# A change to a kernel

A Trainium2 kernel in raw Bass. Each change is traced through the code before it is run; then its result is given, and at the end why.

## The inputs

From the reference program:

~~~python
kernel_name = 'mk_adj_preln_d4_adj_r2_7baa1c'
~~~

The reference program's inputs, by name, type and shape:

~~~text
x: float32 [128, 64, 384]
adj: float32 [128, 64, 64]
L0_gnn_W_left: float32 [2, 384, 384]
L0_gnn_W_right: float32 [2, 384, 384]
L0_gnn_W_lin: float32 [2, 384, 384]
L0_gnn_b_lin: float32 [2, 384]
L0_gnn_ln_a: float32 [2, 384]
L0_gnn_ln_b: float32 [2, 384]
L1_gnn_Wq: float32 [384, 384]
L1_gnn_bq: float32 [384]
L1_gnn_Wk: float32 [384, 384]
L1_gnn_bk: float32 [384]
L1_gnn_Wv: float32 [384, 384]
L1_gnn_bv: float32 [384]
L1_gnn_beta: float32 []
L2_gnn_Wl: float32 [2, 384, 384]
L2_gnn_bl: float32 [2, 384]
L2_gnn_Ws: float32 [2, 384, 384]
L2_gnn_bs: float32 [2, 384]
L2_gnn_Wr: float32 [2, 384, 384]
L2_gnn_br: float32 [2, 384]
L2_gnn_ln_w: float32 [2, 384]
L2_gnn_ln_b: float32 [2, 384]
L3_gnn_Wq: float32 [384, 384]
L3_gnn_Wk: float32 [384, 384]
L3_gnn_Wv: float32 [384, 384]
L3_gnn_bv: float32 [384]
L3_gnn_Wo: float32 [384, 384]
L3_gnn_bo: float32 [384]
~~~

## The kernel

This version passes the check below. Parts that the changes do not touch are left out, as marked.

~~~python
import itertools
from contextlib import ExitStack
import numpy as np
import concourse.bass as bass
from concourse import mybir
F32 = mybir.dt.float32
F32R = mybir.dt.float32r
ALU = mybir.AluOpType
ACT = mybir.ActivationFunctionType
AX = mybir.AxisListType
P = 128
S = 64
H = 384
C = H // P
B = 128
T = 4
GT = T * P
NG = B * S // GT
HEADS = 12
HD = H // HEADS
HC = P // HD
PAIRS = HEADS // 2
LOOP = NG // 2 - 1
LEAD = 32
TEMPER = float(np.sqrt(H))
SCALE1 = 1.0 / float(np.sqrt(np.float32(HD)))
SCALE3 = H ** -0.5
UNBIAS = float(np.sqrt(H / (H - 1.0)))
MASKED = -9000000000000000.0
LN_EPS = 1e-5
(V_L0B0, V_L0B1, V_L0A0, V_L0A1, V_L0N0, V_L0N1, V_BQ, V_BK, V_BV, V_BL0, V_BL1, V_BS0, V_BS1, V_BR0, V_BR1,
 V_G0, V_G1, V_N0, V_N1, V_BV3, V_BO3) = range(21)
K_ID, K_SIDE, K_TRI = range(3)
PHASES = [
# ... lines 35 to 46 left out
COLS = [r for ph in PHASES for r in ph["cols"]]
class Group:
    def __init__(self, n, turn, p, lead=False):
        self.n, self.turn, self.p, self.lead = n, turn, p, lead
    def __add__(self, d):
        return Group(self.n, self.turn, self.p + d)
    @property
    def par(self):
        return self.p % 2
    @property
    def index(self):
        return self.turn * 2 + self.p
    @property
    def slot(self):
        return ((self.turn + self.p // 2) % 2) * 2 + self.p % 2
    @property
    def kind(self):
        return PHASES[self.n]["kind"]
    @property
    def third(self):
        return self.kind == "att3"
    @property
    def att(self):
        return self.kind.startswith("att")
    @property
    def norm(self):
        return PHASES[self.n]["norm"]
    @property
    def second(self):
        return PHASES[self.n]["second"]
class Steps:
    def __init__(self, sem):
        self.sem, self.per, self.base = sem, [], [LEAD]
    def at(self, g, k):
        per = self.per[g.n]
        return g.turn * (2 * per) + (g.p * per + k + 1 + self.base[g.n])
    def add_phase(self, per):
        self.per.append(per)
        self.base.append(self.base[-1] + NG * per)
class Loads:
    def __init__(self, sems):
        self.sems, self.base = sems, [1]
    def sem(self, g):
        return self.sems[g.par]
    def at(self, g):
        return g.turn * 16 + 16 * (g.p // 2 + 1 + self.base[g.n])
    def add_phase(self, used):
        self.base.append(self.base[-1] + (NG // 2 if used else 0))
def graph_layers(nc, x_in, adj, adj_q, adj_t, w_all, v_all, v_cols, beta, masks, x_mid, z_mid, out):
    x_view = [t.rearrange("(g t p) f -> g p t f", p=P, t=T) for t in (x_in, x_mid, z_mid, out)]
# ... lines 97 to 100 left out
    with ExitStack() as ctx:
        def sb(name, shape, dt=F32):
            return ctx.enter_context(nc.sbuf_tensor(name, shape, dt))
        def sem(name):
            return ctx.enter_context(nc.semaphore(name))
# ... lines 106 to 111 left out
        halfs = sb("halfs", [P, 2, T])
        x_ring = sb("x_ring", [P, 4, T, H])
        z_sb = sb("z_sb", [P, T, H])
        def f32r(first, *shape):
            view = fast[:, first:first + int(np.prod(shape))]
            names = "abcde"[:len(shape)]
            return view.rearrange(f"p ({' '.join(names)}) -> p {' '.join(names)}", **dict(zip(names, shape)))
        WM, HM = C * H, C * (GT + S)
# ... lines 120 to 133 left out
        v_x = sb("v_x", [P, T, 2, PAIRS, 2 * HD + 2])
        ROOM = 12352
        room = sb("room", [P, ROOM])
        psum = ctx.enter_context(nc.psum_tensor("psum", [P, 8, 512], F32))
        pp = [psum[:, b, :] for b in (0, 1)]
        s_bank, tp, ob = psum[:, 2:6, 0:C * S], psum[:, 6, 0:H], psum[:, 7, :]
        at = [0]
        SMALL_ATT = 4 * C * GT + 2 * HEADS * S + PAIRS * P + 2 * H + 16
        UPPER = SMALL_ATT + 8 * HEADS + 16
        SMALL = UPPER + T * H + 3 * T * S + 2 * T * S
        def take(*shape):
            n = int(np.prod(shape))
            view = room[:, at[0]:at[0] + n]
            at[0] += n
            assert at[0] <= ROOM, at[0]
            names = "abcde"[:len(shape)]
            if len(shape) == 1:
                return view
            return view.rearrange(f"p ({' '.join(names)}) -> p {' '.join(names)}",
                                  **dict(zip(names, shape)))
# ... lines 154 to 157 left out
        o_n = take(2, H)
        at[0] = SMALL_ATT
        mx, am, sums, rinv = (take(2, HEADS) for _ in range(4))
        at[0] = 0
        h_full = take(2, C, GT)
        n_T = take(C, T, 2, 2, S)
        lin = take(T, H + 1)
        y4 = take(T, H)
        at[0] = UPPER
        sides = take(T, 2, S)
        v_sb = take(T, 2, S)
        ut, et = take(T, S), take(T, S)
        d_k = take(T, S)
        at[0] = SMALL
        bstat4, bmv4 = take(T, 6), take(T, 2)
        root4, rden4, den4, scl4, nscl4 = (take(T) for _ in range(5))
        at[0] = 2 * C * GT
        lin_l = take(T, H)
        lin_s = take(T, H)
        c4 = take(T, H)
        y4c = c4
        at[0] = UPPER
        lin_r = take(T, H)
        es, dm, dj = take(T, S), take(T, S), take(T, S)
        d_x2 = take(2, T, S)
        at[0] = SMALL
        bstat4c, bmv4c = take(T, 6), take(T, 2)
        nmax4 = take(T)
        nms4, esum4, dsum4, diag4 = (take(2, T) for _ in range(4))
        rden4c, rsq4, vv4, scl4c, nscl4c = (take(T) for _ in range(5))
        lin3 = (lin_l, lin_s, lin_r)
        names = ("bn ag ve rstd nb z relu hi lo pp evac_t evac_n s stt mxr absr sub ex sm ri n0 tp pt av o "
                 "olo y xr xb bm bm2 aup alt t1 t2 t3 um nm dd dg dT dT2 cx cc bs ba rp rr vv sq dn rc nbb z1 m1 m2 m3 th mu ninth fs di").split()
        st = {n: Steps(sem(f"{n}_done")) for n in names}
        ld = {n: Loads([sem(f"{n}_even"), sem(f"{n}_odd")]) for n in "x_in z_in adj_in adj_in2 stored".split()}
        settled = sem("settled")
        boot, mask_in, par_in = sem("boot"), sem("mask_in"), sem("par_in")
        col_in, w_split = sem("col_in"), sem("w_split")
        w_in = [sem("w_in_even"), sem("w_in_odd")]
        v_set = sem("v_set")
        blocks_set = sem("blocks_set")
        init_done = sem("init_done")
        A = {n: s.at for n, s in st.items()}
        def done(ins, name):
            return ins.then_inc(st[name].sem, 1)
        def after(eng, name, g, k):
            eng.wait_ge(st[name].sem, A[name](g, k))
        def settle(eng):
            eng.sem_inc(settled, 1)
        def steps_of(ph):
            kind = ph["kind"]
            used = "th hi lo pp evac_n s ex tp " + {
                "gnn": "relu evac_t aup mu t3 dT cx bs ba rp sq dn rc nbb z1 ",
                "gcn": "relu ninth fs um nm dd dg sm di dT cx cc bs ba rp rr vv sq nbb z1 ",
                "att1": "evac_t stt mxr sub ri pt av o xr bm bm2 ",
                "att3": "evac_t stt mxr absr sub sm rc ri n0 pt av o olo y xb xr ",
            }[kind]
            used += "" if ph["norm"] else "bn ag ve rstd nb z "
            used += "m1 m2 xr " if ph["second"] else ""
            used = [name for name in used.split() if kind != "gnn" or name != "tp"]
            whole = "ve rstd nb bm bm2 " + {"gnn": "s mu t3 ex dT rp sq dn rc nbb",
                                            "gcn": "ninth s nm um dd dg sm di tp rp rr vv sq nbb"}.get(kind, "")
            per = {name: 0 if name not in used else C if name in ("relu", "hi", "lo", "th") else
                   1 if name in whole.split() else T for name in st}
# ... lines 222 to 231 left out
        for ph in PHASES:
            for name, per in steps_of(ph).items():
                st[name].add_phase(per)
            for name, loads in ld.items():
                loads.add_phase(bool(ph["norm"]) if name == "z_in" else ph["kind"] == "gnn" if name == "adj_in2" else True)
        def result_of(G):
            return "z1" if PHASES[G.n]["first"] else "xr"
        def sweep(eng, n, body, cross=None):
            for turn in range(LOOP):
                for p in (0, 1):
                    g = Group(n, turn, p)
                    body(g, g + 1, g + 2)
            g, h = Group(n, LOOP, 0), Group(n, LOOP, 1)
            if n + 1 == len(PHASES):
                body(g, h, None)
                body(h, None, None)
            else:
                lead = Group(n + 1, 0, 0, lead=True)
                body(g, h, lead)
                (cross or body)(h, lead, lead + 1)
        def rows(G):
            return rows_all[:, 0:5] if G.n % 2 == 0 else rows_all[:, 5:8]
        def w_slot(G, m):
            return (0, 1, 2)[m] if G.n % 2 == 0 else (3, 4, 5, 0)[m]
        def emptied(eng, X, c):
            after(eng, "lo" if X.att else "relu", X, c)
        def bank_of(G, slot):
            return pp[(G.p + 1 + slot) % 2]
        def turn_bank(F, c):
            slot = {"gnn": H_SLOT, "gcn": GH_SLOT, "att1": A1H_SLOT, "att3": A3H_SLOT}[F.kind][c]
            return bank_of(F, slot)
        T_SLOT, N_SLOT, H_SLOT = (0, 1, 2, 3, 4, 5), (6, 10, 11, 12), (7, 8, 9)
        def slot_of(j):
            return T_SLOT[j] if j < 2 * C else N_SLOT[j - 2 * C]
        A1_SLOT, A1H_SLOT = (0, 1, 2, 3, 4, 5, 7, 9, 11, 12), (6, 8, 10)
        A3_SLOT, A3H_SLOT, Y_SLOT = (0, 1, 2, 3, 5, 6, 8, 11, 13, 15), (7, 10, 12), (4, 9, 14, 16)
        def heads(u):
            return u.rearrange("p (i e d) -> p i e d", e=2, d=HD)
        G_SLOT, GH_SLOT = (0, 1, 2, 3, 4, 5, 6, 7, 11, 12, 13, 14), (8, 9, 10)
        def par_total(n):
            return 16 * sum(len(p["rows"]) for p in PHASES[:n + 1])
        def w_total(n):
            return sum(len(p["mats"]) for p in PHASES[:n + 1])
        block = ctx.enter_context(nc.Block())
        @block.sync
        def _(sp):
            def load_x(g, index):
                src = x_view[0 if g.n < 2 else 1]
                sp.wait_ge(ld["stored"].sem(g), ld["stored"].at(g + -4))
                sp.dma_start(x_ring[:, bass.ds(g.slot, 1)].rearrange("p a t f -> p (a t) f"),
                             src[bass.ds(index, 1)].rearrange("a p t f -> p (a t) f")).then_inc(
                                 ld["x_in"].sem(g), 16)
            def load_z(g, index):
                after(sp, "th", g + -1, C - 1)
                sp.dma_start(z_sb[:], x_view[2][bass.ds(index, 1)].rearrange("a p t f -> p (a t) f")).then_inc(
                    ld["z_in"].sem(g), 16)
            def load_adj(g, index):
                view = adjq_view if g.kind == "gnn" else adjc_view
                sp.dma_start(adjc[:, g.par], view[bass.ds(index, 1)].rearrange(
                    "a p t k -> p (a t) k")).then_inc(ld["adj_in"].sem(g), 16)
                if g.kind == "gnn":
                    sp.dma_start(biasc[:, g.par], adjt_view[bass.ds(index, 1)].rearrange(
                        "a p t q -> p (a t) q")).then_inc(ld["adj_in2"].sem(g), 16)
            def load_w(n, m):
                k = w_total(n - 1) + m
                if k >= 2:
                    sp.wait_ge(w_split, 2 * (k - 1))
                sp.dma_start(w_raw[:, k % 2], w_view[PHASES[n]["mats"][m]]).then_inc(w_in[k % 2], 16)
            def load_rows(n):
                for i, r in enumerate(PHASES[n]["rows"]):
                    sp.dma_start(rows(Group(n, 0, 0))[:, i], v_all[r:r + 1, :].to_broadcast([P, H])).then_inc(par_in, 16)
            def store(g):
                after(sp, result_of(g), g, T - 1)
                dst = x_view[2] if PHASES[g.n]["first"] else x_view[3] if g.n == len(PHASES) - 1 else x_view[1]
                sp.dma_start(dst[bass.ds(g.index, 1)].rearrange("a p t f -> p (a t) f"),
                             x_ring[:, bass.ds(g.slot, 1)].rearrange("p a t f -> p (a t) f")).then_inc(
                                 ld["stored"].sem(g), 16)
            def body(g, X, Z):
                if X and X.norm:
                    load_z(X, X.index)
                store(g)
                if X:
                    load_adj(X, X.index)
                if Z:
                    load_x(Z, Z.index)
            sp.wait_ge(boot, 1)
            sp.dma_start(x_ring[:, 0], x_view[0][0]).then_inc(ld["x_in"].sem(Group(0, 0, 0)), 16)
            sp.dma_start(mask[:], masks.rearrange("m p f -> p m f")).then_inc(mask_in, 16)
            sp.dma_start(beta_sb[:], beta.to_broadcast([P, 1])).then_inc(mask_in, 16)
            load_w(0, 0)
            load_w(0, 1)
            sp.wait_ge(init_done, 1)
            load_x(Group(0, 0, 1), 1)
            load_w(0, 2)
            for i, r in enumerate(COLS):
                sp.dma_start(cols_all[:, i], v_cols[r]).then_inc(col_in, 16)
            load_rows(0)
            for p in (0, 1):
                load_adj(Group(0, 0, p), p)
            for p in (2, 3):
                load_x(Group(0, 0, p), p)
            for n in range(len(PHASES)):
                for turn in range(LOOP - 1):
                    for p in (0, 1):
                        g = Group(n, turn, p)
                        body(g, g + 2, g + 4)
                more = n + 1 < len(PHASES)
                for k in range(4):
                    g = Group(n, LOOP - 1 + k // 2, k % 2)
                    nxt = Group(n + 1, 0, k) if more else None
                    if more and k == 0:
                        load_rows(n + 1)
                        load_w(n + 1, 0)
                        load_w(n + 1, 1)
                    body(g, g + 2 if k < 2 else Group(n + 1, 0, k - 2) if more else None, nxt)
                    if more and k == 1:
                        load_w(n + 1, 2)
                    if more and k == 2 and len(PHASES[n + 1]["mats"]) > 3:
                        load_w(n + 1, 3)
            for par in (0, 1):
                sp.wait_ge(ld["stored"].sems[par], 16 * ld["stored"].base[-1])
        @block.gpsimd
        def _(pool):
            for s in st.values():
                pool.sem_inc(s.sem, LEAD)
            for s in ld.values():
                for q in s.sems:
                    pool.sem_inc(q, 16)
            nc.gpsimd.memset(halfs[:, 0], 0.5).then_inc(boot, 1)
            nc.gpsimd.memset(halfs[:, 1], -0.5).then_inc(init_done, 1)
            pool.wait_ge(init_done, 1)
            pool.wait_ge(mask_in, 32)
            def norm_root(g):
                if g.norm:
                    return
                after(pool, "ve", g, 0)
                after(pool, "z", g, -1)
                done(nc.gpsimd.tensor_tensor(rstd[:], ve[:], halfs[:, 1], ALU.pow), "rstd")
            def n_sides(g):
                pool.wait_ge(ld["adj_in"].sem(g), ld["adj_in"].at(g))
                pool.wait_ge(ld["adj_in2"].sem(g), ld["adj_in2"].at(g))
                after(pool, "mu", g + -1, 0)
                after(pool, "dT", g + -1, 0)
                side = mask[:, K_SIDE].rearrange("p (s k) -> p s k", k=S)
                done(nc.gpsimd.tensor_tensor(sides[:, :, 0], biasc[:, g.par],
                                             side[:, 0].unsqueeze(1).to_broadcast([P, T, S]), ALU.mult), "aup")
                done(nc.gpsimd.tensor_tensor(sides[:, :, 1], adjc[:, g.par],
                                             side[:, 1].unsqueeze(1).to_broadcast([P, T, S]), ALU.mult), "aup")
            def n_keep_d(g):
                after(pool, "ex", g, 0)
                after(pool, "cx", g + -1, 1)
                after(pool, "aup", g, 1)
                done(nc.gpsimd.tensor_tensor(d_k, et, biasc[:, g.par], ALU.mult), "dT")
            def n_sigma(g):
                after(pool, "ba", g, T - 1)
                after(pool, "dn", g + -1, 0)
                done(nc.gpsimd.tensor_tensor(root4, bmv4[:, :, 1], halfs[:, 0], ALU.pow), "sq")
            def affine(g, t):
                y_t, r = (y4, 1) if g.kind == "gnn" else (y4c, 3)
                after(pool, "z1", g, t)
                done(nc.gpsimd.tensor_tensor(y_t[:, t], y_t[:, t], rows(g)[:, r], ALU.mult), "m1")
                after(pool, "m1", g, t)
                done(nc.gpsimd.tensor_tensor(y_t[:, t], y_t[:, t], rows(g)[:, r + 1], ALU.add), "m2")
            def n_body(g, F, X):
                if F:
                    n_sides(F)
                n_sigma(g)
                if X:
                    norm_root(X)
                if g.second:
                    for t in range(T):
                        affine(g, t)
                if F:
                    n_keep_d(F)
            def a_shift(g, t):
                b = t % 2
                after(pool, "mxr", g, t)
                if g.third:
                    after(pool, "absr", g, t)
                done(nc.gpsimd.tensor_tensor(s_sb[:, b], s_sb[:, b], mx[:, b].unsqueeze(2).to_broadcast([P, HEADS, S]),
                                             ALU.subtract), "sub")
            def a_weigh(g, t):
                b = t % 2
                if g.third:
                    after(pool, "ri", g, t)
                    done(nc.gpsimd.tensor_tensor(s_sb[:, b], s_sb[:, b],
                                                 rinv[:, b].unsqueeze(2).to_broadcast([P, HEADS, S]),
                                                 ALU.mult), "n0")
            def a_add(g, t):
                x_t = x_ring[:, bass.ds(g.slot, 1), t].rearrange("p a f -> p (a f)")
                if t == 0:
                    pool.wait_ge(ld["x_in"].sem(g), ld["x_in"].at(g))
                    after(pool, "z", g, T - 1)
                if g.third:
                    settle(pool)
                    done(nc.gpsimd.tensor_tensor(x_t, x_t, rows(g)[:, 1], ALU.add), "xb")
                else:
                    after(pool, "o", g, t)
                    settle(pool)
                    done(nc.gpsimd.tensor_tensor(x_t, x_t, o_n[:, t % 2], ALU.add), "xr")
# ... lines 432 to 448 left out
            def c_attend(G):
                pool.wait_ge(ld["adj_in"].sem(G), ld["adj_in"].at(G))
                after(pool, "ex", G, T - 1)
                entry = G.lead and G.n == 3
                if not entry:
                    after(pool, "tp", G + -1, 0)
                    after(pool, "sm", G + -1, 0)
                done(nc.gpsimd.tensor_tensor(dm, es, adjc[:, G.par], ALU.mult), "dd")
                after(pool, "dd", G, 0)
                if not entry:
                    after(pool, "di", G + -1, 0)
                eye = mask[:, K_TRI, S:2 * S].unsqueeze(1).to_broadcast([P, T, S])
                done(nc.gpsimd.tensor_tensor(dj, dm, eye, ALU.mult), "dg")
            def c_sigma(g):
                after(pool, "vv", g, 0)
                after(pool, "nbb", g + -1, 0)
                after(pool, "z1", g + -1, T - 1)
                done(nc.gpsimd.tensor_tensor(scl4c, vv4, halfs[:, 1], ALU.pow), "sq")
            def c_body(g, F, X):
                if X:
                    norm_root(X)
                if F:
                    c_attend(F)
                c_sigma(g)
                if g.second:
                    for t in range(T):
                        affine(g, t)
            def to_att(g, F, X):
                (n_sigma if g.kind == "gnn" else c_sigma)(g)
                norm_root(X)
                for t in range(T):
                    affine(g, t)
                a_shift(F, 0)
                a_shift(F, 1)
                a_weigh(F, 0)
            def to_gcn(g, F, X):
                a_shift(g, 2)
                norm_root(X)
                a_add(g, 0)
                a_shift(g, 3)
                a_add(g, 1)
                a_add(g, 2)
                c_attend(F)
                a_add(g, 3)
            first = Group(0, 0, 0)
            norm_root(first)
            norm_root(first + 1)
            nc.gpsimd.memset(lin[:, :, H:H + 1], 1.0).then_inc(blocks_set, 1)
            pool.wait_ge(blocks_set, 1)
            pool.wait_ge(par_in, par_total(0))
            n_sides(first)
            n_keep_d(first)
            nc.gpsimd.memset(v_x[:], 0.0).then_inc(v_set, 1)
            pool.wait_ge(v_set, 1)
            for e in (0, 1):
                nc.gpsimd.memset(v_x[e * S:(e + 1) * S, :, :, :, 2 * HD + e:2 * HD + e + 1], 1.0).then_inc(v_set, 1)
            pool.wait_ge(v_set, 3)
            for n in range(len(PHASES)):
                pool.wait_ge(par_in, par_total(n))
                sweep(pool, n, *((n_body,), (n_body, to_att), (a_body, to_gcn), (c_body,), (c_body, to_att), (a_body,))[n])
        @block.tensor
        def _(pe):
            pe.wait_ge(boot, 1)
            pe.wait_ge(mask_in, 32)
            ident = mask[:, K_ID]
            def split_ready(G, m):
                if G.lead:
                    pe.wait_ge(w_split, 2 * (w_total(G.n - 1) + m + 1))
            def turn(X, c, dst):
                if c == 0:
                    if X.norm:
                        pe.wait_ge(ld["z_in"].sem(X), ld["z_in"].at(X))
                    else:
                        after(pe, "z", X, T - 1)
                by_half = dst.rearrange("p (i a b k) -> p i b a k", i=2, a=2, b=2)
                for t in range(T):
                    mm = nc.tensor.transpose(by_half[:, t // 2, t % 2] if X.kind == "gnn" else dst[:, t * P:(t + 1) * P],
                                             z_sb[:, t, c * P:(c + 1) * P], ident)
                done(mm, "th")
            def project(G, dst, m, c_out=None, row=None):
# ... lines 529 to 541 left out
            def n_turn(F, X):
                for c in range(C):
                    if c == 0:
                        after(pe, "evac_t", F, 2 * C - 1)
                    elif c == 1:
                        after(pe, "evac_n", F, 0)
                    else:
                        emptied(pe, X, 0)
                    turn(X, c, turn_bank(F, c))
            def n_part(F, j, X):
                if j == 0:
                    after(pe, "lo", F, C - 1)
                if j < 2:
                    if F.lead and F.n == 0:
                        after(pe, "relu", F, 2 - j)
                    else:
# ... lines 558 to 574 left out
            def n_score(G):
                after(pe, "evac_t", G, 2 * C - 1)
                after(pe, "mu", G + -1, 0)
                for t in range(T):
                    for c in range(C):
                        for a in (0, 1):
                            mm = nc.tensor.matmul(
                                psum[a * S:(a + 1) * S, 2, t * P:(t + 1) * P],
                                h_full[:, G.par, c, t * P + a * S:t * P + (a + 1) * S],
                                n_T[:, c, t, a].rearrange("p s k -> p (s k)"), start=(c == 0), stop=(c == C - 1))
                done(mm, "s")
# ... lines 586 to 598 left out
            def n_body(g, F, X):
                if F:
                    n_part(F, 0, X)
                n_mix(g)
                if F:
                    for j in range(1, 2 * C + 1):
                        n_part(F, j, X)
                    n_score(F)
                    if X:
                        n_turn(F, X)
                    for j in range(2 * C + 1, 2 * C + T):
                        n_part(F, j, X)
            def a_turn(F, X, c):
                if c == 0:
                    after(pe, "evac_t", F, 4)
                elif F.third:
                    after(pe, *(("evac_n", F, 0) if c == 1 else (("lo", X, 1) if X.att else ("relu", X, 1))))
                else:
                    emptied(pe, X, c - 1)
                turn(X, c, turn_bank(F, c))
# ... lines 619 to 662 left out
            def a_score(g, t):
# ... lines 664 to 681 left out
                done(mm, "s")
            def a_turn_p(g, t, half):
                if half == 0:
                    after(pe, "n0" if g.third else "ex", g, t)
                after(pe, "pt", g, 2 * t + half - 1)
                for i in range(3):
                    u = 2 * (3 * half + i)
                    mm = nc.tensor.transpose(tp[:, i * P:(i + 1) * P],
                                             s_sb[:, t % 2, u:u + 2].rearrange("p h k -> p (h k)"), ident)
                done(mm, "tp")
# ... lines 692 to 733 left out
                def part(j):
                    if F:
                        a_part(F, j, X)
                def turn_next(c):
                    if X:
                        a_turn(F, X, c)
# ... lines 740 to 778 left out
            def c_turn(F, X, c):
                if c < 2:
                    after(pe, "evac_n", F, 6 + c)
                else:
                    emptied(pe, X, 0)
                turn(X, c, turn_bank(F, c))
# ... lines 785 to 813 left out
            def c_turn_d(G):
                after(pe, "dd", G, 0)
                after(pe, "dT", G + -1, 2)
                for t in range(T):
                    for a in (0, 1):
                        mm = nc.tensor.matmul(psum[a * S:(a + 1) * S, 3, t * S:(t + 1) * S], dm[:, t],
                                              ident[:, a * S:(a + 1) * S], start=True, stop=True)
                done(mm, "tp")
            def upper(g, t, a, first):
                r = slice(a * S, (a + 1) * S)
                return nc.tensor.matmul(psum[r, 4 + t, 0:H], d_x2[r, 0, t], lin_l[r, t], start=first,
                                        stop=not first, skip_group_check=True)
            def lower(g, t, a, first):
                r = slice((1 - a) * S, (2 - a) * S)
                return nc.tensor.matmul(psum[a * S:(a + 1) * S, 4 + t, 0:H], d_x2[r, 1, t],
                                        lin_r[r, (t - 1 + a) % T], start=first, stop=not first, skip_group_check=True)
# ... lines 830 to 863 left out
            def to_att(g, F, X):
# ... lines 865 to 870 left out
                a_turn(F, X, 1)
                pe.wait_ge(v_set, 3)
                a_score(F, 0)
                a_part(F, 7, X)
# ... lines 875 to 925 left out
        def _(act):
            act.wait_ge(boot, 1)
            def cols(G):
                return cols_all[:, COLS.index(PHASES[G.n]["cols"][0]):]
            def normed(g, *ts):
                if g.norm:
                    return
                for t in ts:
                    if t == 0:
                        after(act, "nb", g, 0)
                        after(act, "th", g + -1, C - 1)
                    settle(act)
                    done(nc.scalar.activation(z_sb[:, t], x_ring[:, bass.ds(g.slot, 1), t].rearrange(
                        "p a f -> p (a f)"), ACT.Identity, bias=negb[:, t:t + 1], scale=rstd[:, t:t + 1]), "z")
            def take_h(F, X, c):
                after(act, "th", X, c)
                src = turn_bank(F, c)
                if X.att:
                    done(nc.scalar.activation(h_hi2[X.par][:, c], src, ACT.Relu), "hi")
                elif X.norm:
                    done(nc.scalar.activation(h_full[:, X.par, c], src, ACT.Relu, bias=cols(X)[:, 1, c:c + 1],
                                              scale=cols(X)[:, 0, c:c + 1]), "relu")
                else:
                    done(nc.scalar.activation(h_full[:, X.par, c], src, ACT.Relu), "relu")
            def n_keep(G, j):
                after(act, "pp", G, j)
                side, c = divmod(j, C)
                done(nc.scalar.activation(n_T[:, c, :, :, side].rearrange("p t a k -> p (t a) k"),
                                          bank_of(G, slot_of(j)).rearrange("p (b k) -> p b k", k=S),
                                          ACT.Identity), "evac_t")
            def n_exps(G):
                after(act, "t3", G, 0)
                after(act, "dT", G + -1, 0)
                done(nc.scalar.activation(et, ut, ACT.Exp, scale=1.0 / TEMPER), "ex")
# ... lines 960 to 976 left out
                def keep(*js):
                    for j in js:
                        if F:
                            n_keep(F, j)
# ... lines 981 to 994 left out
            def a_keep(G, j):
                after(act, "pp", G, j)
                if G.lead and j == 0:
                    act.wait_ge(st["cx"].sem, st["cx"].base[G.n])
                m, c = divmod(j, C)
                dst = (k_T, q_T)[m][:, G.par, c]
                src = bank_of(G, (A3_SLOT if G.third else A1_SLOT)[j])
                if G.third:
                    ins = nc.scalar.activation(dst, src, ACT.Identity)
                else:
                    ins = nc.scalar.activation(dst, src, ACT.Identity, bias=cols(G)[:, m, c:c + 1])
                done(ins, "evac_t")
            def a_exps(g, t):
                after(act, "sub", g, t)
                done(nc.scalar.activation(s_sb[:, t % 2], s_sb[:, t % 2], ACT.Exp), "ex")
            def a_keep_p(g, t, half):
                after(act, "tp", g, 2 * t + half)
                after(act, "av", g, t - 1)
                done(nc.scalar.activation(p_T[:, 3 * half:3 * half + 3].rearrange("p i q -> p (i q)"), tp,
                                          ACT.Identity), "pt")
            def a_keep_o(g, t):
                if g.third:
                    after(act, "av", g, t)
                    after(act, "y", g, t - 2)
                    done(nc.scalar.activation(o_hi[:, t % 2], ob[:, 0:H], ACT.Identity), "o")
            def a_body(g, F, X):
                def turned(j):
                    if F:
                        a_keep(F, j)
                def norms(*ts):
                    if X:
                        normed(X, *ts)
                def tops(c):
                    if X:
                        take_h(F, X, c)
# ... lines 1030 to 1058 left out
            def c_exps(G):
                for t in range(T):
                    if t == 0:
                        after(act, "um", G, 0)
                        after(act, "dd", G + -1, 0)
                        after(act, "rp", G + -2, 0)
                    done(nc.scalar.activation(es[:, t], psum[:, 2, t * S:(t + 1) * S], ACT.Exp, scale=1.0 / TEMPER,
                                              bias=nms4[:, G.par, t:t + 1], accum_out=esum4[:, G.par, t:t + 1]), "ex")
            def ninth_graph(G):
                after(act, "lo", G, C - 1)
                nc.scalar.activation(h_hi9[G.par][:, :, GT:], h_hi9[G.par][:, :, 0:S].bitcast(F32), ACT.Identity)
                done(nc.scalar.activation(h_lo9[G.par][:, :, GT:], h_lo9[G.par][:, :, 0:S].bitcast(F32),
                                          ACT.Identity), "ninth")
            def c_body(g, F, X):
                if F:
                    ninth_graph(F)
                if X:
                    normed(X, 0, 1, 2, 3)
                if F:
                    c_exps(F)
                scaled(g, 0, 1, 2, 3)
                if X:
                    for c in range(C):
                        take_h(F, X, c)
# ... lines 1083 to 1095 left out
                    take_h(F, X, c)
                a_exps(F, 0)
            def to_gcn(g, F, X):
                a_keep_p(g, 0, 0)
                a_exps(g, 1)
                ninth_graph(F)
                a_keep_p(g, 0, 1)
                normed(X, 0)
                a_keep_p(g, 1, 0)
                a_exps(g, 2)
                a_keep_p(g, 1, 1)
                normed(X, 1, 2, 3)
                a_keep_p(g, 2, 0)
                a_exps(g, 3)
                a_keep_p(g, 2, 1)
                c_exps(F)
                for c in range(C):
                    take_h(F, X, c)
                a_keep_p(g, 3, 0)
                a_keep_p(g, 3, 1)
            lead = Group(0, 0, 0, lead=True)
            normed(lead, 0, 1, 2, 3)
            for c in range(C):
                take_h(lead + 1, lead, c)
            for j in range(2 * C):
                n_keep(lead, j)
            normed(lead + 1, 0, 1, 2, 3)
            for c in range(C):
                take_h(lead, lead + 1, c)
            n_exps(lead)
            act.wait_ge(col_in, 16 * len(COLS))
            for n in range(len(PHASES)):
                sweep(act, n, *((n_body,), (n_body, to_att), (a_body, to_gcn), (c_body,), (c_body, to_att), (a_body,))[n])
        @block.vector
        def _(dve):
            dve.wait_ge(boot, 1)
            dve.wait_ge(mask_in, 32)
            def stats_of(g, *halves):
                if g.norm:
                    return
                for half in halves:
                    if half == 0:
                        dve.wait_ge(ld["x_in"].sem(g), ld["x_in"].at(g))
                        after(dve, "ag", g, -1)
                        settle(dve)
                    for t in (2 * half, 2 * half + 1):
                        done(nc.vector.bn_stats(stats[:, t], x_ring[:, bass.ds(g.slot, 1), t].rearrange(
                            "p a f -> p (a f)")), "bn")
                    if half == 1:
                        after(dve, "bn", g, T - 1)
                        after(dve, "nb", g, -1)
                        settle(dve)
                        for t in range(T):
                            done(nc.vector.bn_aggr(mv[:, t], stats[:, t]), "ag")
                        after(dve, "ag", g, T - 1)
                        after(dve, "rstd", g, -1)
                        done(nc.vector.tensor_scalar(ve[:], mv[:, :, 1], LN_EPS, None, ALU.add), "ve")
            def shift_of(g):
                if g.norm:
                    return
                after(dve, "rstd", g, 0)
                after(dve, "z", g, -1)
                done(nc.vector.scalar_tensor_tensor(out=negb[:], in0=mv[:, :, 0], scalar=-1.0, in1=rstd[:],
                                                    op0=ALU.mult, op1=ALU.mult), "nb")
            def split_h(F, X, c):
                hi, lo = h_hi2[X.par][:, c], h_lo2[X.par][:, c]
                if X.att:
                    after(dve, "hi", X, c)
                    done(nc.vector.scalar_tensor_tensor(out=lo, in0=turn_bank(F, c), scalar=0.0, in1=hi.bitcast(F32),
                                                        op0=ALU.max, op1=ALU.subtract), "lo")
                else:
                    src = h_full[:, X.par, c]
                    after(dve, "relu", X, c)
                    done(nc.vector.tensor_copy(hi, src), "hi")
                    after(dve, "hi", X, c)
                    done(nc.vector.tensor_tensor(lo, src, hi.bitcast(F32), ALU.subtract), "lo")
            def split_w(n, *ms):
                for m in ms:
                    k = w_total(n - 1) + m
                    g = Group(n, 0, 0)
                    raw, hi, lo = w_raw[:, k % 2], w_hi[w_slot(g, m)], w_lo[w_slot(g, m)]
                    dve.wait_ge(w_in[k % 2], 16 * (k // 2 + 1))
                    if m == 3:
                        dve.wait_ge(st["pp"].sem, st["pp"].base[n])
                    nc.vector.tensor_copy(hi[:], raw).then_inc(w_split, 1)
                    dve.wait_ge(w_split, 2 * k + 1)
                    nc.vector.tensor_tensor(lo[:], raw, hi[:].bitcast(F32), ALU.subtract).then_inc(w_split, 1)
            def next_w(F, X, *ms):
                if X and X.lead:
                    split_w(X.n, *[m for m in ms if m < 2])
                elif F and F.lead:
                    split_w(F.n, *[m for m in ms if m >= 2 and m < len(PHASES[F.n]["mats"])])
            def add_x(g, *ts):
                for t in ts:
                    if not g.second:
                        return
                    x_t = x_ring[:, bass.ds(g.slot, 1), t].rearrange("p a f -> p (a f)")
                    if t == 0:
                        dve.wait_ge(ld["x_in"].sem(g), ld["x_in"].at(g))
                    after(dve, "m2", g, t)
                    settle(dve)
                    done(nc.vector.scalar_tensor_tensor(out=x_t, in0=(y4 if g.kind == "gnn" else y4c)[:, t], scalar=0.0,
                                                        in1=x_t, op0=ALU.max, op1=ALU.add), "xr")
            def n_nat(G, t):
                if G.lead and t == 0:
                    dve.wait_ge(par_in, par_total(G.n))
                after(dve, "pp", G, 2 * C + t)
                after(dve, "cx", G + -1, 1)
                done(nc.vector.tensor_tensor(lin[:, t, 0:H], bank_of(G, slot_of(2 * C + t))[:, 0:H], rows(G)[:, 0],
                                             ALU.add), "evac_n")
# ... lines 1206 to 1219 left out
            def n_scale(g):
                after(dve, "sq", g, 0)
                after(dve, "rp", g, 0)
                after(dve, "rc", g + -1, 0)
                done(nc.vector.scalar_tensor_tensor(out=den4, in0=root4, scalar=UNBIAS, in1=rden4, op0=ALU.mult,
                                                    op1=ALU.add), "dn")
                after(dve, "dn", g, 0)
                after(dve, "z1", g + -1, T - 1)
                done(nc.vector.reciprocal(scl4, den4), "rc")
                after(dve, "rc", g, 0)
                done(nc.vector.scalar_tensor_tensor(out=nscl4, in0=bmv4[:, :, 0], scalar=-1.0, in1=scl4,
                                                    op0=ALU.mult, op1=ALU.mult), "nbb")
            def n_scores(G):
                after(dve, "s", G, 0)
                after(dve, "aup", G, 1)
                after(dve, "t3", G + -1, 0)
                done(nc.vector.tensor_tensor(v_sb.rearrange("p t s k -> p (t s k)"), psum[:, 2, :],
                                             sides.rearrange("p t s k -> p (t s k)"), ALU.mult), "mu")
                after(dve, "mu", G, 0)
                after(dve, "ex", G + -1, 0)
                done(nc.vector.tensor_tensor(ut, v_sb[:, :, 0], v_sb[:, :, 1], ALU.add), "t3")
            def n_body(g, F, X):
                def nat(*ts):
                    for t in ts:
                        if F:
                            n_nat(F, t)
# ... lines 1246 to 1266 left out
            def a_nat(g, t):
                if g.lead and t == 0:
                    dve.wait_ge(par_in, par_total(g.n))
                    dve.wait_ge(v_set, 3)
                after(dve, "pp", g, 2 * C + t)
                after(dve, "av", g + -1, t)
# ... lines 1273 to 1281 left out
            def a_bias(g):
                if g.third:
                    return
                dve.wait_ge(ld["adj_in"].sem(g), ld["adj_in"].at(g))
                if g.lead:
                    dve.wait_ge(st["dT"].sem, st["dT"].base[g.n])
# ... lines 1288 to 1295 left out
            def a_soft(g, t):
                b = t % 2
                third = g.third
                if t == 0 and third:
                    dve.wait_ge(ld["adj_in"].sem(g), ld["adj_in"].at(g))
                bias = adjc if third else biasc
                after(dve, "s", g, t)
# ... lines 1303 to 1314 left out
            def a_sums(g, t):
                b = t % 2
                if g.third:
                    after(dve, "ex", g, t)
                    done(nc.vector.tensor_reduce(sums[:, b], s_sb[:, b], AX.X, ALU.add), "sm")
                    after(dve, "sm", g, t)
                    done(nc.vector.reciprocal(sums[:, b], sums[:, b]), "rc")
                    after(dve, "rc", g, t)
                    done(nc.vector.scalar_tensor_tensor(out=rinv[:, b], in0=am[:, b], scalar=0.0,
                                                        in1=sums[:, b], op0=ALU.is_gt, op1=ALU.mult), "ri")
# ... lines 1325 to 1341 left out
            def a_add_x(g, t):
                if not g.third:
                    return
                x_t = x_ring[:, bass.ds(g.slot, 1), t].rearrange("p a f -> p (a f)")
                after(dve, "xb", g, t)
                after(dve, "y", g, t)
                src = bank_of(g + 1, Y_SLOT[t])[:, 0:H]
                done(nc.vector.tensor_tensor(x_t, src, x_t, ALU.add), "xr")
            def a_body(g, F, X):
                def low(c):
                    if X:
                        split_h(F, X, c)
                def nat(t):
                    if F:
                        a_nat(F, t)
# ... lines 1357 to 1392 left out
            def c_nat(G, i):
                if G.lead and i == 0:
                    dve.wait_ge(par_in, par_total(G.n))
                m, t = divmod(i, T)
                after(dve, "pp", G, i)
                if m == 1:
                    after(dve, "cc", G + -1, T - 1)
                else:
                    after(dve, "cx", G + -1, 1)
                done(nc.vector.tensor_tensor(lin3[m][:, t], bank_of(G, G_SLOT[i])[:, 0:H], rows(G)[:, m], ALU.add),
                     "evac_n")
# ... lines 1404 to 1433 left out
            def c_scale(g):
                after(dve, "sq", g, 0)
                after(dve, "z1", g + -1, T - 1)
                done(nc.vector.scalar_tensor_tensor(out=nscl4c, in0=bmv4c[:, :, 0], scalar=-1.0, in1=scl4c,
                                                    op0=ALU.mult, op1=ALU.mult), "nbb")
            def c_top(G):
                after(dve, "s", G, 0)
                after(dve, "um", G + -1, 0)
                done(nc.vector.tensor_reduce(nmax4, psum[:, 2, 0:T * S].rearrange("p (t k) -> p t k", k=S), AX.X,
                                             ALU.max, negate=True), "nm")
                after(dve, "nm", G, 0)
                after(dve, "ex", G + -2, T - 1)
                done(nc.vector.tensor_scalar(nms4[:, G.par], nmax4, 1.0 / TEMPER, None, ALU.mult), "um")
            def c_sums(G):
                after(dve, "dd", G, 0)
                after(dve, "rp", G + -2, 0)
                done(nc.vector.tensor_reduce(dsum4[:, G.par], dm, AX.X, ALU.add), "sm")
                after(dve, "dg", G, 0)
                after(dve, "cc", G + -2, T - 1)
                done(nc.vector.tensor_reduce(diag4[:, G.par], dj, AX.X, ALU.add), "di")
            def c_keep_d(G, side):
                after(dve, "tp", G, 0)
                d_T = psum[:, 3, 0:T * S].rearrange("p (t k) -> p t k", k=S)
                if side == 0:
                    done(nc.vector.tensor_tensor(d_x2[:, 0], d_T, mask[:, K_TRI, 0:S].unsqueeze(1).to_broadcast(
                        [P, T, S]), ALU.mult), "dT")
                    return
                below = mask[:, K_SIDE, S:2 * S].unsqueeze(1).to_broadcast([P, T, S])
                top, low = slice(0, S), slice(S, 2 * S)
                for src, dst in ((top, low), (low, top)):
                    done(nc.vector.tensor_tensor(d_x2[dst, 1], d_T[src], below[src], ALU.mult), "dT")
            def c_body(g, F, X):
                def nat(*js):
                    for j in js:
                        if F:
                            c_nat(F, j)
                def turned(c):
                    if X:
                        split_h(F, X, c)
# ... lines 1473 to 1515 left out
            def to_att(g, F, X):
# ... lines 1517 to 1527 left out
                shift_of(X)
                split_w(F.n, 2)
                add_x(g, 0, 1, 2, 3)
                a_bias(F)
                if F.third:
                    split_w(F.n, 3)
                split_h(F, X, 0)
                a_nat(F, 0)
# ... lines 1536 to 1543 left out
            def to_gcn(g, F, X):
                def nat(*js):
                    for j in js:
                        c_nat(F, j)
# ... lines 1548 to 1557 left out
                nat(4)
                a_keep_o(g, 1)
                nat(5)
                split_w(F.n, 2)
                nat(6)
                c_top(F)
                nat(7)
                a_keep_o(g, 2)
                split_h(F, X, 0)
                split_h(F, X, 1)
                c_sums(F)
                nat(8)
                split_h(F, X, 2)
                nat(9)
                c_keep_d(F, 0)
                c_keep_d(F, 1)
                a_keep_o(g, 3)
                nat(10, 11)
            lead = Group(0, 0, 0, lead=True)
            stats_of(lead, 0, 1)
            shift_of(lead)
            stats_of(lead + 1, 0, 1)
            split_w(0, 0)
            for c in range(C):
                split_h(lead + 1, lead, c)
            shift_of(lead + 1)
            split_w(0, 1, 2)
            n_nat(lead, 0)
            n_scores(lead)
            for c in range(C):
                split_h(lead, lead + 1, c)
            for t in (1, 2, 3):
                n_nat(lead, t)
            for n in range(len(PHASES)):
                sweep(dve, n, *((n_body,), (n_body, to_att), (a_body, to_gcn), (c_body,), (c_body, to_att), (a_body,))[n])
def _masks():
    m = np.zeros((3, P, P), np.float32)
    m[K_ID] = np.eye(P)
    q, k = np.arange(P)[:, None] % S, np.arange(S)[None, :]
    m[K_SIDE] = np.concatenate([k <= q, k > q], axis=1)
    m[K_TRI] = np.concatenate([k < q, k == q], axis=1)
    return m
def kernel(**inputs):
    import numpy as _np
    import concourse.bacc as _bacc
    from concourse import mybir as _mybir
    from concourse.bass_utils import run_bass_kernel_spmd as _run
# ... lines 1605 to 1607 left out
    for l in (0, 1):
        mats += [a["L0_gnn_W_left"][l], a["L0_gnn_W_right"][l], a["L0_gnn_W_lin"][l].T]
    by_pair = _np.arange(H).reshape(PAIRS, 2, HD).transpose(1, 0, 2).reshape(-1)
    mats += [a["L1_gnn_Wq"], a["L1_gnn_Wk"], a["L1_gnn_Wv"][:, by_pair]]
    for l in (0, 1):
# ... lines 1613 to 1621 left out
    arrays = {
        "x_in": _np.ascontiguousarray(a["x"].reshape(B * S, H)),
        "adj": _np.ascontiguousarray(a["adj"]),
        "adj_q": _np.ascontiguousarray(by_half),
# ... lines 1626 to 1633 left out
    args = [nc.dram_tensor(k, v.shape, _mybir.dt.from_np(v.dtype), kind="ExternalInput").ap()
            for k, v in arrays.items()]
    args += [nc.dram_tensor(k, (B * S, H), _mybir.dt.float32, kind="Internal").ap() for k in ("x_mid", "z_mid")]
    args.append(nc.dram_tensor("out_0", (B * S, H), _mybir.dt.float32, kind="ExternalOutput").ap())
# ... lines 1638 to 1641 left out
~~~

## The check

Each version is built for the chip and then run in the instruction-level simulator with its race detector on. The run must end, and the outputs must be finite and agree with the reference within bounds. A version can fail by a data race, a semaphore race, a deadlock, NaN or inf, wrong values, a read of memory that it has not written, or a refusal by the build. The simulator fills memory that was never written with NaN and refuses most reads of bytes that still belong to an earlier tile. The race detector takes semaphore waits and drains, with what follows from them, as order. Queue order serves between TensorE's matmuls and transposes, except in the row-tile case below; on another engine it does not order a compute instruction's write after an earlier compute instruction's read, whatever the distance. It also counts as data races, when nothing orders them, two engines on one PSUM bank and 32-partition quadrant, reads included; two matmuls from different row tiles of one tiling mode into one bank and quadrant; and two Pool instructions in which different Q7 cores both read or both write the same 16 partitions, the cores being counted from each operand's start partition. A wait on an engine's compute instruction covers its earlier compute instructions. Most reads of SBUF or PSUM bytes last written under another tensor's name are refused, padding included.

## Change 1, to the kernel above

~~~diff
--- before.py
+++ after.py
@@ -197,6 +197,8 @@
         v_set = sem("v_set")
         blocks_set = sem("blocks_set")
         init_done = sem("init_done")
+        x_half = sem("x_half")
+        warm = sem("warm")
         A = {n: s.at for n, s in st.items()}
         def done(ins, name):
             return ins.then_inc(st[name].sem, 1)
@@ -315,7 +317,8 @@
                 if Z:
                     load_x(Z, Z.index)
             sp.wait_ge(boot, 1)
-            sp.dma_start(x_ring[:, 0], x_view[0][0]).then_inc(ld["x_in"].sem(Group(0, 0, 0)), 16)
+            sp.dma_start(x_ring[:, 0, 0:2], x_view[0][0][:, 0:2]).then_inc(x_half, 16)
+            sp.dma_start(x_ring[:, 0, 2:4], x_view[0][0][:, 2:4]).then_inc(ld["x_in"].sem(Group(0, 0, 0)), 16)
             sp.dma_start(mask[:], masks.rearrange("m p f -> p m f")).then_inc(mask_in, 16)
             sp.dma_start(beta_sb[:], beta.to_broadcast([P, 1])).then_inc(mask_in, 16)
             load_w(0, 0)
@@ -329,6 +332,8 @@
             for p in (0, 1):
                 load_adj(Group(0, 0, p), p)
             for p in (2, 3):
+                if p == 3:
+                    after(sp, "ag", Group(0, 0, 1), T - 1)
                 load_x(Group(0, 0, p), p)
             for n in range(len(PHASES)):
                 for turn in range(LOOP - 1):
@@ -360,6 +365,11 @@
             nc.gpsimd.memset(halfs[:, 0], 0.5).then_inc(boot, 1)
             nc.gpsimd.memset(halfs[:, 1], -0.5).then_inc(init_done, 1)
             pool.wait_ge(init_done, 1)
+            nc.gpsimd.memset(v_x[:], 0.0).then_inc(v_set, 1)
+            pool.wait_ge(v_set, 1)
+            for e in (0, 1):
+                nc.gpsimd.memset(v_x[e * S:(e + 1) * S, :, :, :, 2 * HD + e:2 * HD + e + 1], 1.0).then_inc(v_set, 1)
+            pool.wait_ge(v_set, 3)
             pool.wait_ge(mask_in, 32)
             def norm_root(g):
                 if g.norm:
@@ -498,11 +508,6 @@
             pool.wait_ge(par_in, par_total(0))
             n_sides(first)
             n_keep_d(first)
-            nc.gpsimd.memset(v_x[:], 0.0).then_inc(v_set, 1)
-            pool.wait_ge(v_set, 1)
-            for e in (0, 1):
-                nc.gpsimd.memset(v_x[e * S:(e + 1) * S, :, :, :, 2 * HD + e:2 * HD + e + 1], 1.0).then_inc(v_set, 1)
-            pool.wait_ge(v_set, 3)
             for n in range(len(PHASES)):
                 pool.wait_ge(par_in, par_total(n))
                 sweep(pool, n, *((n_body,), (n_body, to_att), (a_body, to_gcn), (c_body,), (c_body, to_att), (a_body,))[n])
@@ -1114,6 +1119,9 @@
                 a_keep_p(g, 3, 0)
                 a_keep_p(g, 3, 1)
             lead = Group(0, 0, 0, lead=True)
+            act.wait_ge(init_done, 1)
+            nc.scalar.activation(z_sb[:, 0, 0:T], halfs[:, 1], ACT.Identity).then_inc(warm, 1)
+            act.wait_ge(warm, 1)
             normed(lead, 0, 1, 2, 3)
             for c in range(C):
                 take_h(lead + 1, lead, c)
@@ -1129,13 +1137,16 @@
         @block.vector
         def _(dve):
             dve.wait_ge(boot, 1)
-            dve.wait_ge(mask_in, 32)
             def stats_of(g, *halves):
                 if g.norm:
                     return
                 for half in halves:
+                    opening = g.n == 0 and g.index == 0
+                    if half == 0 and opening:
+                        dve.wait_ge(x_half, 16)
+                    if half == (1 if opening else 0):
+                        dve.wait_ge(ld["x_in"].sem(g), ld["x_in"].at(g))
                     if half == 0:
-                        dve.wait_ge(ld["x_in"].sem(g), ld["x_in"].at(g))
                         after(dve, "ag", g, -1)
                         settle(dve)
                     for t in (2 * half, 2 * half + 1):
@@ -1576,10 +1587,11 @@
             lead = Group(0, 0, 0, lead=True)
             stats_of(lead, 0, 1)
             shift_of(lead)
+            split_w(0, 0)
             stats_of(lead + 1, 0, 1)
-            split_w(0, 0)
             for c in range(C):
                 split_h(lead + 1, lead, c)
+            dve.wait_ge(mask_in, 32)
             shift_of(lead + 1)
             split_w(0, 1, 2)
             n_nat(lead, 0)
~~~

### Trace

1. The diff, hunk by hunk.
- Hunk 1: two new semaphores, `x_half` and `warm`.
- Hunk 2: the first load into `x_ring[:, 0]` is split: tiles 0:2 raise `x_half` by 16, tiles 2:4 raise `x_in_even` by 16.
- Hunk 3: SP waits on `ag` of group (0,0,1), step 3, before `load_x` of p = 3.
- Hunks 4 and 5: the `v_x` memsets with their `v_set` waits move on Pool from just before the sweep to just after `pool.wait_ge(init_done, 1)`.
- Hunk 6: ScalarE waits on `init_done`, writes `z_sb[:, 0, 0:T]` from `halfs[:, 1]`, raises `warm` and waits for it.
- Hunk 7: VectorE loses its opening `mask_in` wait; `stats_of` waits on `x_half` for half 0 and on `x_in` for half 1 of the opening group.
- Hunk 8: `split_w(0, 0)` moves ahead of `stats_of(lead + 1, 0, 1)`; the `mask_in` wait returns before `shift_of(lead + 1)`.

2. New semaphores. `names` holds 57 entries, `ld` gives 10, and the singles were 11: 78 before, 80 after, against 256 on a core. Neither new semaphore is preset by Pool; each has one increment and is waited at its full value (16 and 1). Both waits can be met in one way only.

3. The split load. `x_view[0][0]` is `[128, 4, 384]`; `[:, 0:2]` is `[128, 2, 384]`, as is `x_ring[:, 0, 0:2]`. The halves are disjoint. `x_in_even` still receives a single 16 for group 0: preset 16, target `16 * (0 + 1 + 1)` = 32. Does every reader of tiles 0 and 1 follow `x_half`? `opening` holds only for `g.n == 0 and g.index == 0`; the sweep passes X = g + 2, with indices 2 to 15 and then leads of phase 1, so only the prologue call qualifies. Half 0: `dve.wait_ge(x_half, 16)`, then `bn_stats` of t = 0, 1. Half 1: wait `x_in_even` >= 32, then t = 2, 3. ScalarE's `normed(lead)` waits on `nb` step 0, which VectorE raises in `shift_of(lead)` after both waits. The store of slot 0 waits on `result_of(g)`, raised later still. For every other group the condition reduces to `half == 0`, the old wait. All printed readers are covered.

4. Can `x_in_even` >= 32 be met by the load of p = 2 instead? That load raises the same semaphore to 48. The Trainium skill's page "DMA: Bandwidth & Descriptors" warns that two DMAs in flight on one semaphore can fill each other's count. What holds p = 2 back is `load_w(0, 2)`: k = 2, `sp.wait_ge(w_split, 2 * (k - 1))` = 2, which `split_w(0, 0)` raises. That call still follows `stats_of(lead, 0, 1)`, hence the wait at 32. The even semaphore stays ordered.

5. The odd semaphore. Group (0,0,1) targets 32 on `x_in_odd`; p = 3 raises it to 48. Formerly `w_split` >= 2 implied that `stats_of(lead + 1)` had passed its wait. With `split_w(0, 0)` moved earlier this no longer follows. The new line waits `ag` >= 1·4 + 3 + 1 + 32 = 40: preset 32, four `bn_aggr` of group 0 give 36, four of group 1 give 40. Those follow the wait at 32. The value is passed by single increments from one engine, and the gap is closed.

6. Does the new SP wait form a cycle? To reach `ag` = 40 VectorE needs: `x_half` and `x_in_even`; `rstd` of group 0 from Pool; `w_in[0]` >= 16 from `load_w(0, 0)`; `x_in_odd` >= 32 from `load_x(Group(0, 0, 1), 1)`. All these DMAs are issued before the wait. Inside `stats_of(lead + 1)`: `ag` >= 36, `bn` >= 40, `nb` >= 33 from `shift_of(lead)`. In `shift_of(lead)`: `rstd` >= 33, `z` >= 32 (preset). Pool's `norm_root(first)` needs `mask_in` >= 32 and `ve` >= 33, both available. SP's `load_x` for p = 1 waits `stored_odd` >= 16·(−3 // 2 + 2) = 0, after `init_done`. Nothing in the chain needs the load of p = 3.

7. The moved `split_w(0, 0)`. k = 0: wait `w_in[0]` >= 16, copy, wait `w_split` >= 1, subtract, total 2. The order of `w_split` increments is unchanged. `w_in[0]` rises to 32 only by `load_w(0, 2)`, behind `w_split` >= 2, which also protects `w_raw[:, 0]` from being overwritten early. Its VectorE neighbours write `negb` and `stats`, different tensors. The definitions of `w_raw`, `w_hi` and `w_lo` are left out.

8. The moved memsets. `v_x` is its own tensor, apart from `room`. The sequence travels whole: zero fill, wait 1, two fills of ones on partitions 0–63 at column 64 and 64–127 at column 65, wait 3. Each fill starts its partition count at its own start, so could different Q7 cores write the same 16 partitions? The two fills cover disjoint partitions, and the wait at 1 separates both from the zero fill. `pe.wait_ge(v_set, 3)` and `dve.wait_ge(v_set, 3)` are kept. No wait was dropped from the old place except those on `v_set`, which now lie earlier on the same engine. `v_set` has no preset. The move only delays Pool's start.

9. The warm-up activation. Input `halfs[:, 1]` is `[128, 4]` float32 in SBUF, output `z_sb[:, 0, 0:T]` is `[128, 4]`: legal for ScalarE. The input is written by the memset that raises `init_done`, and `act.wait_ge(init_done, 1)` precedes the read; SP and Pool wait on the same single increment. The next write of those bytes is `normed(lead, 0)`, writing `z_sb[:, 0]` whole, behind `act.wait_ge(warm, 1)`. TensorE reads `z_sb` only after `z` step 3, and the `load_z` DMA waits on `th`, downstream of that. If phase 0 had `norm` set, `normed` would return early, but the prologue issues no `load_z` and its `take_h` needs `th`, so `normed` is the first writer in the passing code. The −0.5 values are overwritten before any read. Pool's reads of `halfs[:, 1]` are reads in SBUF beside a read.

10. The moved `mask_in` wait. Between the old and new places VectorE runs `stats_of`, `shift_of`, `split_w` and `split_h`, all printed; none names `mask` or `beta_sb`. The wait at 32 is the full count of both DMAs, and it precedes `n_nat`, `n_scores` and the sweeps. TensorE and Pool keep their own waits. `dve.wait_ge(boot, 1)` stays, so the presets are ordered as before.

11. Steady state. The counts of `bn`, `ag`, `ve`, `z` and `x_in` per group are unchanged: for turn 3, p = 1, `x_in_odd` still targets 48 + 32 = 80, and the last trips are untouched. No SBUF or PSUM space is added.

12. Weighing. No fault follows from the printed lines. The riskiest effect is the load of p = 3 on `x_in_odd`, unguarded once `split_w(0, 0)` moved, and `after(sp, "ag", Group(0, 0, 1), T - 1)` closes it. The riskiest new write, into `z_sb[:, 0, 0:T]`, is closed by `act.wait_ge(warm, 1)`. The version is expected to pass.

Verdict before the run: it passes the check (chance of passing: 88 in 100).

### Result

The version passed the check. It also gave the right result on a Trainium2 chip.

## Why change 1 passed

A near version failed with a semaphore race:

~~~text
SemaphoreRace: SP (I-78) increments semaphore 163:x_in_odd from 32 to 48 and is not ordered after DVE (I-29775)'s wait for it >= 32, which can be met by SP (I-61) (incremented it to 32) and also by this update: on hardware the wait may pass after either.
~~~

From that version to this one:

~~~diff
--- before.py
+++ after.py
@@ -333,4 +333,6 @@
                 load_adj(Group(0, 0, p), p)
             for p in (2, 3):
+                if p == 3:
+                    after(sp, "ag", Group(0, 0, 1), T - 1)
                 load_x(Group(0, 0, p), p)
             for n in range(len(PHASES)):
~~~

The weak place was `x_in_odd`. VectorE waits for it at 32 in `stats_of(lead + 1, 0, 1)`, and the prologue's `load_x` for p = 3 raises it to 48. In the earlier kernel, `load_w(0, 2)` held SP at `w_split` >= 2, and `split_w(0, 0)` came after that `stats_of` call, so the later load followed the wait. The change moves `split_w(0, 0)` earlier and removes this order.

The added `after(sp, "ag", Group(0, 0, 1), T - 1)` restores it. It waits for 32 + 4 + 3 + 1 = 40, reached only by the fourth `bn_aggr` of group 1, which follows the wait at 32.

The near version lacks only this guard. Its message names the pair: SP (I-78) raising `x_in_odd` from 32 to 48, unordered with the wait of DVE (I-29775) that SP (I-61) also meets. I-78 is likely the p = 3 load and I-61 the p = 1 load.

The rule behind the message: a later load's increment that could also meet an earlier wait must be ordered after that wait, or after the increments that the wait counted. The Trainium skill's page "DMA: Bandwidth & Descriptors" agrees: two DMAs in flight on one semaphore can fill each other's count, and stale data was observed on trn2. The near version on a chip: not run.

The trace in hindsight. Step 5 decided it: it saw that moving `split_w(0, 0)` freed the p = 3 load on `x_in_odd`, and counted the `ag` wait to 40. The near version's message confirms that risk. Step 2 miscounts: `names` holds 62 entries, not 57, so the kernel has 83 semaphores before the change and 85 after, not 78 and 80. Its conclusion stands, since 85 is well below 256.

Steps 3 and 6 took phase 0 to have no `norm`, which rests on the left-out `PHASES` entries; step 9 argues for it from the prologue. The value 0 that step 4 uses for `w_total(-1)` follows from the printed `PHASES[:n + 1]`, which is empty for n = -1. Step 7 rested on the left-out definitions of `w_raw`, `w_hi` and `w_lo`. The pass settles these for the check, along with the absence of a cycle in step 6.

To carry over. When a prologue call is moved earlier on one engine, list the semaphore it raises and the DMAs gated on it, and check that each later DMA on a shared load semaphore still follows the earlier wait at the lower value, or the increments which that wait counted.
